# A change to a kernel

A Trainium2 kernel in Tile for eight cores. Each change is traced through the code before it is run; then its result is given, and at the end why.

## The inputs

From the reference program:

~~~python
kernel_name = 'mk_macaron_d1_jaxref_r8_c5fa5e'
_drawn_inputs = setup_float32
def setup_float32(seed: int=0):
    np.random.seed(seed)
    _w = jnp.asarray
    def _L0_attn_setup():
        import jax, jax.numpy as jnp
        import numpy as np
        import math
        T = 0.28
        EPS = 1e-06
        D_MODEL = 128
        N_HEADS = 16
        D_K = D_MODEL // N_HEADS
        def compute_radius(t, epsilon):
            raw = math.sqrt(4.0 * t * math.log(1.0 / epsilon))
            return max(int(math.ceil(raw * 2.0)), 1)
        RADIUS = compute_radius(T, EPS)
        WIN = RADIUS + 1
        key = jax.random.key(0)
        ks = jax.random.split(key, 5)
        B, S = (2, 512)
        x = jax.random.normal(ks[0], (B, S, D_MODEL), dtype=jnp.float32)
        scale = 1.0 / math.sqrt(D_MODEL)
        Wq = jax.random.normal(ks[1], (D_MODEL, D_MODEL), dtype=jnp.float32) * scale
        Wk = jax.random.normal(ks[2], (D_MODEL, D_MODEL), dtype=jnp.float32) * scale
        Wv = jax.random.normal(ks[3], (D_MODEL, D_MODEL), dtype=jnp.float32) * scale
        Wo = jax.random.normal(ks[4], (D_MODEL, D_MODEL), dtype=jnp.float32) * scale
        return {'x': x, 'Wq': Wq, 'Wk': Wk, 'Wv': Wv, 'Wo': Wo}
    _L0_attn_in = _L0_attn_setup()
    def _L0_ffn_setup():
        import jax, jax.numpy as jnp
        import numpy as np
        D = 128
        H = 512
        E = 8
        K = 2
        B, S = (4, 256)
        key = jax.random.key(0)
        ks = jax.random.split(key, 8)
        def lin(k, fan_in, shape):
            bound = 1.0 / np.sqrt(fan_in)
            return jax.random.uniform(k, shape, jnp.float32, -bound, bound)
        return {'x': jax.random.normal(ks[0], (B, S, D), jnp.float32), 'Wg': lin(ks[1], D, (D, E)), 'bg': lin(ks[2], D, (E,)), 'W1': lin(ks[3], D, (E, D, H)), 'b1': lin(ks[4], D, (E, H)), 'W2': lin(ks[5], H, (E, H, D)), 'b2': lin(ks[6], H, (E, D))}
    _L0_ffn_in = _L0_ffn_setup()
    _d = {'L0_attn_x': _L0_attn_in['x'], 'L0_attn_Wq': _L0_attn_in['Wq'], 'L0_attn_Wk': _L0_attn_in['Wk'], 'L0_attn_Wv': _L0_attn_in['Wv'], 'L0_attn_Wo': _L0_attn_in['Wo'], 'L0_ffn_Wg': _L0_ffn_in['Wg'], 'L0_ffn_bg': _L0_ffn_in['bg'], 'L0_ffn_W1': _L0_ffn_in['W1'], 'L0_ffn_b1': _L0_ffn_in['b1'], 'L0_ffn_W2': _L0_ffn_in['W2'], 'L0_ffn_b2': _L0_ffn_in['b2']}
    _x0 = _d['L0_attn_x']
    _d['L0_attn_x'] = jax.random.normal(jax.random.fold_in(jax.random.key(0), 1), (32, 256, 128), dtype=_x0.dtype)
    del _x0
    return _d
def setup_float32(seed=0):
    import zlib
    import numpy as np
    out = dict(_drawn_inputs(seed))
    spreads = {}
    factors = {'L0_ffn_bg': 4.247, 'L0_ffn_b1': 8.0, 'L0_ffn_b2': 6.171}
    for name, (base, spread) in spreads.items():
        noise = np.random.default_rng([zlib.crc32(name.encode()), seed]).standard_normal(out[name].shape)
        drawn = base * np.exp(spread * noise) if base else spread * noise
        out[name] = jnp.asarray(drawn.astype(out[name].dtype))
    for name, factor in factors.items():
        out[name] = (out[name] * factor).astype(out[name].dtype)
    return out
def setup_inputs():
    return {k: jnp.asarray(v).astype(jnp.bfloat16) for k, v in setup_float32(0).items()}
~~~

## The kernel

This version passes the check below.

~~~python
import numpy as np
import ml_dtypes
from contextlib import ExitStack
from concourse import mybir
import concourse.bass as bass
from concourse.ap import AP
F32 = mybir.dt.float32
BF = mybir.dt.bfloat16
AF = mybir.ActivationFunctionType
OP = mybir.AluOpType
AX = mybir.AxisListType
NE, H, D, W = 8, 512, 128, 9
G, T, P = 4, 2, 128
S = 256
EPS = 1e-5
INV2T = 1.0 / (2.0 * 0.28)
FIRST = (-1, -1, 0.5, 1, 2.5, 3)
REST = (3, 3.5, 4, 4.5, 6, 7.5, 9.5, 10, 10.5, 11)
ATTN = (2, 3, 4.5, 5, 5.5, 8, 11, 12, 12.5, 13, 13.5, 14, 14.5, 15, 15.5, 16.5, 17, 18, 19.5, 20, 20.5, 22, 23.5, 24)
HOLD = (1, 3)
def input_shard_spec():
    return {"L0_attn_x": (("core_a", "core_b", "hbm"), None, None)}
def _consts():
    bf = ml_dtypes.bfloat16
    d = np.arange(128)
    sel = np.zeros((128, 2, 32), np.float32)
    selt = np.zeros((128, 8, 128), np.float32)
    for c in range(8):
        sel[d, c % 2, 16 * (c % 2) + d // 8] = 1.0
        selt[16 * c + d // 8, c, d] = 1.0
    mask = np.zeros((128, W, 8), np.float32)
    for j in range(W):
        for t in range(8):
            if t + j < 8:
                mask[0:16, j, t] = -1e30
    rest = np.concatenate([sel.reshape(128, 64), mask.reshape(128, 72), selt.reshape(128, 1024)], 1)
    return np.eye(128, dtype=np.float32).astype(bf), rest.astype(bf)
def kernel(tc, ins, outs):
    nc = tc.nc
    id_np, rest_np = _consts()
    id_d, rest_d = nc.inline_tensor(id_np, name="c_id"), nc.inline_tensor(rest_np, name="c_rest")
    with ExitStack() as es:
        cst = es.enter_context(tc.sbuf_pool(name="cst", bufs=1))
        wk = es.enter_context(tc.sbuf_pool(name="wk", bufs=2))
        xtp = es.enter_context(tc.sbuf_pool(name="xtp", bufs=5))
        gk = es.enter_context(tc.sbuf_pool(name="gk", bufs=3))
        bk = es.enter_context(tc.sbuf_pool(name="bk", bufs=5))
        hp = es.enter_context(tc.sbuf_pool(name="hp", bufs=6))
        ph = es.enter_context(tc.psum_pool(name="ph", bufs=3))
        py = es.enter_context(tc.psum_pool(name="py", bufs=2))
        pf = es.enter_context(tc.psum_pool(name="pf", bufs=1))
        pa = es.enter_context(tc.psum_pool(name="pa", bufs=2))
        nc.scalar.preload_act_table(AF.Gelu)
        warm = cst.tile([P, 512], BF, name="warm")
        nc.vector.memset(warm[:], 0.0)
        mhalf = cst.tile([P, 3 * T], F32, name="mhalf")
        nc.vector.memset(mhalf[:], -0.5)
        x0 = cst.tile([P, T, D], BF, name="x0")
        x123 = cst.tile([P, G - 1, T, D], BF, name="x123")
        xs = [x0[:]] + [x123[:, g] for g in range(G - 1)]
        xv = ins["L0_attn_x"][:, :, :].flatten_outer_dims().rearrange("(g p t) d -> p g t d", g=G, p=P)
        w1r = cst.tile([P, NE, H], BF, name="w1r")
        w1b = cst.tile([P, NE, H], BF, name="w1b")
        w1f = cst.tile([P, NE, H], BF, name="w1f")
        w2 = cst.tile([P, NE, 4, D], BF, name="w2")
        ident = cst.tile([P, P], BF, name="ident")
        rest = cst.tile([P, 64 + 72 + 1024], BF, name="rest")
        sel = rest[:, 0:64].rearrange("p (c j) -> p c j", c=2)
        mask = rest[:, 64:136].rearrange("p (c j) -> p c j", c=W)
        selt = rest[:, 136:1160].rearrange("p (c j) -> p c j", c=8)
        wgr = cst.tile([P, NE], BF, name="wgr")
        wgb = cst.tile([P, NE], BF, name="wgb")
        wgh = cst.tile([P, NE], BF, name="wgh")
        wgl = cst.tile([P, NE], BF, name="wgl")
        b2f = cst.tile([P, 3, T, D], BF, name="b2f")
        wqkvo = [cst.tile([P, D], BF, name=n) for n in ("Wq", "Wk", "Wv", "Wo")]
        wq, wk_, wv, wo = wqkvo
        W1, W2 = ins["L0_ffn_W1"], ins["L0_ffn_W2"]
        nc.gpsimd.dma_start(out=w1f[127:128, :, :], in_=ins["L0_ffn_b1"][:, :].rearrange("(o e) h -> o e h", o=1))
        nc.vector.memset(wgl[:], 0.0)
        nc.gpsimd.dma_start(out=wgh[127:128, :], in_=ins["L0_ffn_bg"][:].rearrange("(o e) -> o e", o=1))
        nc.sync.dma_start(out=x0[:], in_=xv[:, 0])
        nc.scalar.dma_start(out=ident[:], in_=id_d[:, :])
        nc.scalar.dma_start(out=wgr[:], in_=ins["L0_ffn_Wg"][:, :])
        nc.scalar.dma_start(out=wgb[:], in_=ins["L0_ffn_Wg"][127, :].partition_broadcast(P))
        for i, (lo, n) in enumerate(((0, 1), (1, 1), (2, 2), (4, 2), (6, 2))):
            hi = lo + n
            nc.sync.dma_start(out=w1r[:, lo:hi], in_=W1[lo:hi, :, :].rearrange("e d h -> d e h"))
            nc.sync.dma_start(out=w1b[:, lo:hi], in_=W1[lo:hi, 127, :].partition_broadcast(P))
            nc.sync.dma_start(out=w2[:, lo:hi], in_=W2[lo:hi, :, :].rearrange("e (p c) d -> p e c d", c=4))
            if i == 2:
                nc.sync.dma_start(out=x123[:], in_=xv[:, 1:G])
        for n, w_ in zip(("Wq", "Wk", "Wv", "Wo"), wqkvo):
            nc.sync.dma_start(out=w_[:], in_=ins["L0_attn_" + n][:, :])
        nc.sync.dma_start(out=rest[:], in_=rest_d[:, :])
        def load_b2():
            nc.gpsimd.memset(b2f[:], 0.0)
            for i in range(3):
                for t in range(T):
                    r0 = 8 * (T * i + t)
                    nc.gpsimd.dma_start(out=b2f[r0:r0 + 8, i, t, :], in_=ins["L0_ffn_b2"][:, :])
        xnf = []
        kvpad = []
        gtp = []
        for g in range(G):
            xn = cst.tile([P, T, D], BF, name=f"xnf{g}")
            nc.vector.memset(xn[:, :, 127:128], 1.0)
            xnf.append(xn)
            k = cst.tile([P, 2, 264], BF, name=f"kp{g}")
            v = cst.tile([P, 264], BF, name=f"vp{g}")
            nc.vector.memset(k[:, 0, 0:8], 0.0)
            nc.vector.memset(v[:, 0:8], 0.0)
            kvpad.append((k, v))
        for i in range(2):
            gp = cst.tile([P, P], BF, name=f"gtp{i}")
            nc.vector.memset(gp[:], 0.0)
            gtp.append(gp)
        def win(tile_, off, *dims):
            a = tile_[:, off:off + 1]
            return AP(a.tensor, a.offset, [list(a.ap[0])] + [list(d_) for d_ in dims])
        wgd = cst.tile([P, NE], F32, name="wgd")
        def fold_wg():
            nc.vector.tensor_tensor(wgd[:], wgr[:], wgb[:], op=OP.subtract)
            nc.vector.tensor_copy(wgh[0:127, :], wgd[0:127, :])
            nc.vector.tensor_tensor(wgl[0:127, :], wgd[0:127, :], wgh[0:127, :], op=OP.subtract)
        folded = set()
        def fold_w1(e):
            if e not in folded:
                folded.add(e)
                nc.vector.tensor_tensor(w1f[0:127, e], w1r[0:127, e], w1b[0:127, e], op=OP.subtract)
        rs_i = []
        def layernorm(x, tag, xn, nd, pool, mid=None):
            st = wk.tile([P, T, 6], F32, name="st" + tag)
            mv = wk.tile([P, T, 2], F32, name="mv" + tag)
            for t in range(T):
                nc.vector.bn_stats(st[:, t, :], x[:, t, :])
            for t in range(T):
                nc.vector.bn_aggr(mv[:, t, :], st[:, t, :])
            ve = wk.tile([P, T], F32, name="ve" + tag)
            nc.vector.tensor_scalar(ve[:], mv[:, :, 1], EPS, None, op0=OP.add)
            rs = wk.tile([P, T], F32, name="rs" + tag)
            rs_i.append(nc.gpsimd.tensor_tensor(rs[:], ve[:], mhalf[:, 0:T], op=OP.pow).ins)
            if mid is not None:
                mid()
            yield
            for t in range(T):
                nc.vector.tensor_scalar(xn[:, t, 0:nd], x[:, t, 0:nd], mv[:, t, 0:1], rs[:, t:t + 1],
                                        op0=OP.subtract, op1=OP.mult)
            return pool.tile([P, T, P], BF, name="pt", tag="pf" if pool is pf else "pa")
        def ffn_norm(x, g, mid=None):
            pt = yield from layernorm(x, "f", xnf[g], D - 1, pf, mid)
            yield
            for t in range(T):
                nc.tensor.transpose(pt[:, t, :], xnf[g][:, t, :], ident[:])
            xnT = xtp.tile([P, T, P], BF, name="xnT")
            state["first"] = nc.vector.tensor_copy(xnT[:], pt[:]).ins
            return xnT
        gcount = [0]
        def ffn_gates(xl, xnTs, idx):
            n = len(xl)
            nt = n * T
            pl = pf.tile([P, nt, NE], F32, name="pl", tag="pf")
            for t in range(nt):
                for i in range(2):
                    nc.tensor.matmul(pl[:, t, :], lhsT=xnTs[t // T][:, t % T, :], rhs=(wgh, wgl)[i][:],
                                     start=(i == 0), stop=(i == 1))
            lg0 = gk.tile([P, nt, NE], F32, name="lg0")
            nc.vector.tensor_copy(lg0[:], pl[:])
            top = gk.tile([P, nt, 8], F32, name="top")
            for t in range(nt):
                nc.vector.max(top[:, t, :], lg0[:, t, :])
            lg = gk.tile([P, nt, NE], F32, name="lg")
            nc.vector.tensor_tensor(lg[:], lg0[:], top[:, :, 0:1].to_broadcast([P, nt, NE]), op=OP.subtract)
            th = gk.tile([P, nt, NE], F32, name="th")
            nc.scalar.activation(th[:], lg[:], AF.Tanh, scale=0.5)
            ge = gk.tile([P, nt, NE], F32, name="ge")
            nc.vector.tensor_tensor(ge[:], lg0[:], top[:, :, 1:2].to_broadcast([P, nt, NE]), op=OP.is_ge)
            yield
            den = gk.tile([P, nt, NE], F32, name="den")
            nc.vector.tensor_scalar(den[:], th[:], -1.0, 1.0, op0=OP.mult, op1=OP.add)
            nc.vector.reciprocal(den[:], den[:])
            ex = gk.tile([P, nt, NE], F32, name="ex")
            nc.vector.scalar_tensor_tensor(ex[:], th[:], 1.0, den[:], op0=OP.add, op1=OP.mult)
            sm = gk.tile([P, nt], F32, name="sm")
            nc.vector.tensor_reduce(sm[:], ex[:], axis=AX.X, op=OP.add)
            nc.vector.reciprocal(sm[:], sm[:])
            gt = gk.tile([P, nt, NE], F32, name="gt")
            nc.vector.tensor_tensor(ge[:], ge[:], ex[:], op=OP.mult)
            nc.vector.scalar_tensor_tensor(gt[:], ge[:], 0.5, sm[:].unsqueeze(2).to_broadcast([P, nt, NE]),
                                           op0=OP.mult, op1=OP.mult)
            for i in range(n):
                gates[idx[i]] = gt[:, T * i:T * i + T, :]
            gtb = gtp[gcount[0] % 2]
            gcount[0] += 1
            nc.gpsimd.tensor_copy(gtb[:, 0:nt * NE], gt[:].rearrange("p t e -> p (t e)"))
            yield
            pg = pf.tile([P, P], BF, name="pg", tag="pf")
            nc.tensor.transpose(pg[:], gtb[:], ident[:])
            gT = gk.tile([P, P], BF, name="gT")
            nc.vector.tensor_copy(gT[:], pg[:])
            yield
            for i in range(n):
                pb = pf.tile([P, T, D], F32, name="pb", tag="pf")
                nc.tensor.matmul(pb[:].rearrange("p t d -> p (t d)"), lhsT=gT[:],
                                 rhs=b2f[:, i].rearrange("p t d -> p (t d)"), start=True, stop=True)
                base = bk.tile([P, T, D], F32, name="base")
                nc.vector.tensor_tensor(base[:], pb[:], xl[i], op=OP.add)
                bases[idx[i]] = base
                accumulate(idx[i])
                if i < n - 1:
                    yield
        state, gates, bases, xT, hTs, accs, p2s, result = {}, {}, {}, {}, {}, {}, {}, {}
        JOBS = [(i, (0, 1)) for i in range(2 * G - 1)] + [(2 * G - 1, (0,)), (2 * G - 1, (1,))]
        W1OPS, W2OPS = [], []
        for jb, (_, ts) in enumerate(JOBS):
            for e in range(NE):
                W1OPS += [(jb, e, h) for h in range(len(ts))]
                W2OPS += [(jb, e, t) for t in ts]
        def w1_op(jb, e, h):
            k, ts = JOBS[jb]
            n = len(ts)
            if h == 0:
                hTs[jb, e] = hp.tile([P, 4, n * P], BF, name="hT")
            p1 = ph.tile([P, 4 // n, n * P], F32, name="p1")
            src = xT[k][:, ts[0]:ts[0] + n, :].rearrange("d t p -> d (t p)")
            c0 = 4 // n * h
            for c in range(4 // n):
                nc.tensor.matmul(p1[:, c, :], lhsT=w1f[:, e].rearrange("d (m c) -> d m c", c=4)[:, :, c0 + c],
                                 rhs=src, start=True, stop=True)
            nc.scalar.activation(hTs[jb, e][:, c0:c0 + 4 // n, :], p1[:], AF.Gelu)
        pend = {}
        def accumulate(k):
            if k in bases:
                for tmp in pend.pop(k, []):
                    for i in range(2):
                        nc.gpsimd.tensor_tensor(bases[k][:], bases[k][:], tmp[:, i], op=OP.add)
        def w2_op(jb, e, t):
            k, ts = JOBS[jb]
            single = len(ts) == 1
            if t == ts[0] and (single or e % 2 == 0):
                p2s[jb] = py.tile([P, 2, T, D], F32, name="p2")
            p2 = p2s[jb]
            for c in range(4):
                nc.tensor.matmul(p2[:, e % 2, t, :], lhsT=hTs[jb, e][:, c, (t - ts[0]) * P:(t - ts[0] + 1) * P],
                                 rhs=w2[:, e, c, :], start=(c == 0), stop=(c == 3))
            last = e == NE - 1 and t == ts[-1]
            if last:
                res = cst.tile([P, len(ts), D], F32 if k < G else BF, name=f"res{jb}")
                result[jb] = res[:]
            if single:
                base = bases[k]
                nc.vector.scalar_tensor_tensor(res[:, 0, :] if last else base[:, t, :], p2[:, e % 2, t, :],
                                               gates[k][:, t, e:e + 1], base[:, t, :], op0=OP.mult, op1=OP.add)
            if single or e % 2 == 0 or t == 0:
                return last
            gv = gates[k].rearrange("p t e -> p e t")[:, e - 1:e + 1, :].unsqueeze(3).to_broadcast([P, 2, T, D])
            tmp = hp.tile([P, 2, T, D], F32, name="tmp")
            nc.vector.tensor_tensor(tmp[:], p2[:], gv, op=OP.mult)
            if not last:
                pend.setdefault(k, []).append(tmp)
                accumulate(k)
                return False
            base = bases[k]
            eng = nc.vector if k < G else nc.gpsimd
            eng.tensor_tensor(base[:], base[:], tmp[:, 0], op=OP.add)
            eng.tensor_tensor(res[:], base[:], tmp[:, 1], op=OP.add)
            return True
        def attn(x, g):
            xn = wk.tile([P, T, D], BF, name="xna")
            pt = yield from layernorm(x, "a", xn, D, pa)
            yield
            for t in range(T):
                nc.tensor.transpose(pt[:, t, :], xn[:, t, :], ident[:])
            xnT = wk.tile([P, P, T], BF, name="xnTa")
            nc.scalar.activation(xnT[:].rearrange("d p t -> d t p"), pt[:], AF.Copy)
            xf = xnT[:].rearrange("d p t -> d (p t)")
            k, v = kvpad[g]
            yield
            pq = pa.tile([P, 2, S], F32, name="pq", tag="pa")
            for i, w_ in enumerate((wk_, wq)):
                nc.tensor.matmul(pq[:, i, :], lhsT=w_[:], rhs=xf, start=True, stop=True)
            nc.vector.tensor_copy(k[:, :, 8:264], pq[:])
            yield
            pv = pa.tile([P, S], F32, name="pv", tag="pa")
            nc.tensor.matmul(pv[:], lhsT=wv[:], rhs=xf, start=True, stop=True)
            nc.scalar.activation(v[:, 8:264], pv[:], AF.Copy)
            yield
            q = k[:, 1, 8:264]
            prod = wk.tile([P, W, S], BF, name="prod")
            for eng, j0, jn in ((nc.gpsimd, 7, 2), (nc.vector, 0, 4), (nc.vector, 4, 3)):
                eng.tensor_tensor(prod[:, j0:j0 + jn, :], q.unsqueeze(1).to_broadcast([P, jn, S]),
                                  win(k[:, 0], j0, (1, jn), (1, S)), op=OP.mult)
            yield
            ps = pa.tile([P, W, 32], F32, name="ps", tag="pa")
            for par in range(2):
                for cg in range(4):
                    c = 2 * cg + par
                    nc.tensor.matmul(ps[32 * cg:32 * cg + 32, :, :], lhsT=sel[:, par, :],
                                     rhs=prod[:, :, c * 32:(c + 1) * 32], start=(par == 0), stop=(par == 1 and cg > 0))
            nc.tensor.matmul(ps[0:32, :, 0:8], lhsT=ident[:, 0:32], rhs=mask, start=False, stop=True)
            mx = wk.tile([P, 32], F32, name="mx")
            nc.vector.tensor_reduce(mx[:], ps[:].rearrange("p w t -> p t w"), axis=AX.X, op=OP.max)
            s = wk.tile([P, W, 32], F32, name="s")
            nc.vector.tensor_tensor(s[:], ps[:], mx[:].unsqueeze(1).to_broadcast([P, W, 32]), op=OP.subtract)
            state["hold"] = (state["now"] + HOLD[0], state["now"] + HOLD[1])
            ex = wk.tile([P, W, 32], BF, name="exa")
            nc.scalar.activation(ex[:], s[:], AF.Exp, scale=INV2T)
            yield
            sm = wk.tile([P, 32], F32, name="sma")
            nc.vector.tensor_reduce(sm[:], ex[:].rearrange("p w t -> p t w"), axis=AX.X, op=OP.add)
            nc.vector.reciprocal(sm[:], sm[:])
            ew = wk.tile([P, W, 32], BF, name="ew")
            nc.vector.tensor_tensor(ew[:], ex[:], sm[:].unsqueeze(1).to_broadcast([P, W, 32]), op=OP.mult)
            ev = wk.tile([P, W, S], BF, name="ev")
            for c in range(8):
                yield
                pe = pa.tile([P, W, 32], F32, name="pe", tag="pa")
                nc.tensor.matmul(pe[:], lhsT=selt[:, c, :], rhs=ew[:], start=True, stop=True)
                o_ = ev[:, :, 32 * c:32 * c + 32]
                vv = win(v, 32 * c, (1, W), (1, 32))
                if c in (1, 4):
                    es_ = wk.tile([P, W, 32], BF, name="es")
                    nc.scalar.activation(es_[:], pe[:], AF.Copy)
                    nc.gpsimd.tensor_tensor(o_, es_[:], vv, op=OP.mult)
                else:
                    nc.vector.tensor_tensor(o_, pe[:], vv, op=OP.mult)
            yield
            po = pa.tile([P, T, D], F32, name="po", tag="pa")
            for t in range(T):
                for j in range(W):
                    nc.tensor.matmul(po[:, t, :], lhsT=ev[:, j, :].rearrange("d (i t) -> d i t", t=T)[:, :, t],
                                     rhs=wo[:], start=(j == 0), stop=(j == W - 1))
                if t == 0:
                    yield
            x2 = cst.tile([P, T, D], F32, name=f"x2_{g}")
            nc.vector.tensor_tensor(x2[:], po[:], x, op=OP.add)
            xT[G + g] = yield from ffn_norm(x2[:], g)
            yield
            yield from ffn_gates([x2[:]], [xT[G + g]], [G + g])
        def prep_first():
            xT[0] = yield from ffn_norm(xs[0], 0, lambda: fold_w1(0))
            yield
            fold_wg()
            yield from ffn_gates(xs[0:1], [xT[0]], [0])
        def prep_rest():
            n = G - 1
            st = wk.tile([P, n * T, 6], F32, name="st3")
            mv = wk.tile([P, n * T, 2], F32, name="mv3")
            for t in range(n * T):
                nc.vector.bn_stats(st[:, t, :], x123[:, t // T, t % T, :])
            for t in range(n * T):
                nc.vector.bn_aggr(mv[:, t, :], st[:, t, :])
            ve = wk.tile([P, n * T], F32, name="ve3")
            nc.vector.tensor_scalar(ve[:], mv[:, :, 1], EPS, None, op0=OP.add)
            rs = wk.tile([P, n * T], F32, name="rs3")
            nc.gpsimd.tensor_tensor(rs[:], ve[:], mhalf[:], op=OP.pow)
            yield
            for t in range(n * T):
                nc.vector.tensor_scalar(xnf[1 + t // T][:, t % T, 0:D - 1], x123[:, t // T, t % T, 0:D - 1],
                                        mv[:, t, 0:1], rs[:, t:t + 1], op0=OP.subtract, op1=OP.mult)
            for g in range(1, G):
                yield
                pt = pf.tile([P, T, P], BF, name="pt", tag="pf")
                for t in range(T):
                    nc.tensor.transpose(pt[:, t, :], xnf[g][:, t, :], ident[:])
                xT[g] = xtp.tile([P, T, P], BF, name="xnT")
                nc.vector.tensor_copy(xT[g][:], pt[:])
            yield
            yield from ffn_gates(xs[1:], [xT[g] for g in range(1, G)], [1, 2, 3])
        def output(jb):
            k, ts = JOBS[jb]
            n, g = len(ts), k - G
            every = cst.tile([P, 8, n * D], BF, name=f"every{jb}")
            with tc.collective(replica_groups=[list(range(8))], shared_outs=[every[:]], sems=1) as cc:
                (recv,) = cc.sems
                cc.remote_dma_broadcast_einops(every[:], result[jb].rearrange("p t d -> p (t d)"), remote_sem=recv,
                                               repeat="R p f -> S p R f")
                cc.wait_inc(recv, 16, acquire=[every[:]])
            for h in range(2):
                nc.sync.dma_start(out=ov[g, :, 4 * h:4 * h + 4, ts[0]:ts[0] + n],
                                  in_=every[:, 4 * h:4 * h + 4, :].rearrange("p r (t d) -> p r t d", t=n))
        ov = outs[0][:, :, :].flatten_outer_dims().rearrange("(r g p t) d -> g p r t d", r=8, g=G, p=P)
        todo = []
        def launch(gen, dues):
            next(gen)
            todo.extend((due, gen) for due in dues)
        def run_due(now):
            for item in sorted([i_ for i_ in todo if i_[0] <= now], key=lambda i_: i_[0]):
                todo.remove(item)
                next(item[1], None)
        PE, DVE = mybir.EngineType.PE, mybir.EngineType.DVE
        state["hold"] = (-1, -1)
        w1_done = 0
        def next_w1():
            nonlocal w1_done
            w1_op(*W1OPS[w1_done])
            w1_done += 1
        def steps(lo, hi):
            for j in range(lo, hi):
                now = state["now"] = j / 2
                if j == 1:
                    with tc.issue_after(rs_i[0]):
                        load_b2()
                if j == 3:
                    launch(prep_rest(), REST)
                if j % 2 == 0 and j // 2 + 2 < NE:
                    for e in range(j // 2 + 1, j // 2 + 3):
                        fold_w1(e)
                run_due(now)
                if not state["hold"][0] <= now < state["hold"][1]:
                    lead = 4 if j < 8 else 6
                    for _ in range(2 if j % 2 == 0 or j < 2 else 1):
                        if w1_done < min(j + lead, len(W1OPS)):
                            next_w1()
                while w1_done < min(j + 2, len(W1OPS)):
                    next_w1()
                jb, e, t = W2OPS[j]
                if w2_op(jb, e, t):
                    if JOBS[jb][0] < G:
                        launch(attn(result[jb], jb), [now + 0.5 + d_ for d_ in ATTN])
                    else:
                        output(jb)
        with tc.manual_schedule(engines={PE, DVE}):
            pw = ph.tile([P, 512], F32, name="p1")
            for _ in range(11):
                nc.tensor.matmul(pw[:], lhsT=warm[:, 0:P], rhs=warm[:], start=True, stop=True)
            launch(prep_first(), FIRST)
            run_due(-1)
            steps(0, 4)
        with tc.manual_schedule(engines={DVE}):
            with tc.issue_after(state["first"]):
                steps(4, len(W2OPS))
~~~

## The check

Each version is built for the chip and then run in the instruction-level simulator with its race detector on. The run must end, and the outputs must be finite and agree with the reference within bounds. A version can fail by a data race, a semaphore race, a deadlock, NaN or inf, wrong values, a read of memory that it has not written, or a refusal by the build. The simulator fills memory that was never written with NaN and refuses most reads of bytes that still belong to an earlier tile. Tile gives a tile its slot at its first write; tiles of one tag take their slots in the order in which the code first writes them, while other ready work may be reordered; a deadlock over slots is found when the kernel is built. The race detector takes semaphore waits and drains, with what follows from them, as order. Queue order serves between TensorE's matmuls and transposes, except in the row-tile case below; on another engine it does not order a compute instruction's write after an earlier compute instruction's read, whatever the distance. It also counts as data races, when nothing orders them, two engines on one PSUM bank and 32-partition quadrant, reads included; two matmuls from different row tiles of one tiling mode into one bank and quadrant; and two Pool instructions in which different Q7 cores both read or both write the same 16 partitions, the cores being counted from each operand's start partition. A wait on an engine's compute instruction covers its earlier compute instructions. Most reads of SBUF or PSUM bytes last written under another tensor's name are refused, padding included.

## Change 1, to the kernel above

~~~diff
--- before.py
+++ after.py
@@ -76,17 +76,17 @@
         wqkvo = [cst.tile([P, D], BF, name=n) for n in ("Wq", "Wk", "Wv", "Wo")]
         wq, wk_, wv, wo = wqkvo
         W1, W2 = ins["L0_ffn_W1"], ins["L0_ffn_W2"]
+        nc.gpsimd.dma_start(out=ident[:], in_=id_d[:, :])
         nc.gpsimd.dma_start(out=w1f[127:128, :, :], in_=ins["L0_ffn_b1"][:, :].rearrange("(o e) h -> o e h", o=1))
         nc.vector.memset(wgl[:], 0.0)
+        nc.gpsimd.dma_start(out=wgr[:], in_=ins["L0_ffn_Wg"][:, :])
+        nc.gpsimd.dma_start(out=wgb[:], in_=ins["L0_ffn_Wg"][127, :].partition_broadcast(P))
         nc.gpsimd.dma_start(out=wgh[127:128, :], in_=ins["L0_ffn_bg"][:].rearrange("(o e) -> o e", o=1))
         nc.sync.dma_start(out=x0[:], in_=xv[:, 0])
-        nc.scalar.dma_start(out=ident[:], in_=id_d[:, :])
-        nc.scalar.dma_start(out=wgr[:], in_=ins["L0_ffn_Wg"][:, :])
-        nc.scalar.dma_start(out=wgb[:], in_=ins["L0_ffn_Wg"][127, :].partition_broadcast(P))
         for i, (lo, n) in enumerate(((0, 1), (1, 1), (2, 2), (4, 2), (6, 2))):
             hi = lo + n
             nc.sync.dma_start(out=w1r[:, lo:hi], in_=W1[lo:hi, :, :].rearrange("e d h -> d e h"))
-            nc.sync.dma_start(out=w1b[:, lo:hi], in_=W1[lo:hi, 127, :].partition_broadcast(P))
+            nc.scalar.dma_start(out=w1b[:, lo:hi], in_=W1[lo:hi, 127, :].partition_broadcast(P))
             nc.sync.dma_start(out=w2[:, lo:hi], in_=W2[lo:hi, :, :].rearrange("e (p c) d -> p e c d", c=4))
             if i == 2:
                 nc.sync.dma_start(out=x123[:], in_=xv[:, 1:G])
@@ -339,8 +339,8 @@
             yield from ffn_gates([x2[:]], [xT[G + g]], [G + g])
         def prep_first():
             xT[0] = yield from ffn_norm(xs[0], 0, lambda: fold_w1(0))
-            yield
             fold_wg()
+            yield
             yield from ffn_gates(xs[0:1], [xT[0]], [0])
         def prep_rest():
             n = G - 1
@@ -393,6 +393,7 @@
         w1_done = 0
         def next_w1():
             nonlocal w1_done
+            fold_w1(W1OPS[w1_done][1])
             w1_op(*W1OPS[w1_done])
             w1_done += 1
         def steps(lo, hi):
@@ -403,9 +404,8 @@
                         load_b2()
                 if j == 3:
                     launch(prep_rest(), REST)
-                if j % 2 == 0 and j // 2 + 2 < NE:
-                    for e in range(j // 2 + 1, j // 2 + 3):
-                        fold_w1(e)
+                if j % 2 == 0 and j // 2 + 1 < NE:
+                    fold_w1(j // 2 + 1)
                 run_due(now)
                 if not state["hold"][0] <= now < state["hold"][1]:
                     lead = 4 if j < 8 else 6
~~~

### Trace

1. The hunks, in order.
 - Setup DMAs: the loads of `ident`, `wgr` and `wgb` move from `nc.scalar` to `nc.gpsimd`, around the `w1f` row and `wgh` row loads.
 - Loop over expert chunks: the five `w1b` loads move from `nc.sync` to `nc.scalar`.
 - `prep_first`: `fold_wg()` goes before a `yield` instead of after it. It touches `wgr`, `wgb`, `wgd`, `wgh`, `wgl`.
 - `next_w1`: `fold_w1(W1OPS[w1_done][1])` is added before `w1_op`. It touches `w1f`, `w1r`, `w1b`.
 - `steps`: even `j` now folds one expert, `j // 2 + 1`, where two were folded. No shape, pool, tag or PSUM bank changes.

2. Are the moved loads legal on their new queues? `ident` is bf16 from a bf16 inline tensor, and `wgr` and `wgb` are bf16 tiles filled from bf16 inputs. None transposes. The Trainium skill's DMA page ties only the plain transpose to HWDGE, and only cast and accumulate to SWDGE. A plain copy can be issued from SP, ACT or GpSimd. `w1b` on `nc.scalar` is likewise a plain bf16 copy; its source repeats with partition step 0, and the same page allows a source to repeat. The destination `w1b[:, lo:hi]` names each element once, with 128 partitions in dim 0. This closes for legality.

3. Descriptor volume. SWDGE `ident` is 128 runs of 256 bytes; `wgr` is 128 runs of 16 bytes, and `wgb` the same. These are a few hundred descriptors. On ACT, the largest `w1b` load has 128 partitions and 2 experts with 1 KiB runs: 256 runs over 16 engines is 16 each, far below 65,535. Closed.

4. Do the loads keep their consumers ordered? `ident` is read first by `nc.tensor.transpose(pt[:, t, :], xnf[g][:, t, :], ident[:])`, traced in `prep_first` after the setup. `wgr` and `wgb` are read first in `fold_wg`, and `w1b` in `fold_w1`, all traced later than the loads. Tile derives a semaphore wait from each of these tile writes, so the change of queue changes which semaphore is awaited, not whether there is one.
 GpSimd now issues five setup loads plus six in `load_b2`, eleven in all, where there were eight. Tile has 8 DMA-SW processors, so some must carry two loads. Could one shared count be met by the wrong load? The HW side already carries more than eight: `nc.sync` issued 1 + 15 + 1 + 4 + 1 = 22. Tile assigns all these semaphores from its vector clock; nothing in the code sets them by hand. The printed lines leave no hand-made wait that could be confused, though how Tile reuses a DMA-SW lane is not printed. A small doubt remains here.

5. Is the write of `wgh` row 127 by DMA disjoint from the fold? The DMA writes `wgh[127:128, :]`; `fold_wg` writes `wgh[0:127, :]` and reads `wgh[0:127, :]` for `wgl`. Row 127 of `wgl` stays zero from `nc.vector.memset(wgl[:], 0.0)`, traced earlier on DVE. Rows 0 to 126 of `wgl` are written by that memset and then the fold, a WAW Tile tracks. All 128 rows of both are written before the gate matmul. Closed.

6. Does moving `fold_wg` change the number of resumptions? `launch` runs to the `yield` in `layernorm`. The first due at -1 runs the normalising writes and stops at the `yield` in `ffn_norm`. The second due at -1 does the transposes and the `xnT` copy, sets `state["first"]`, returns `xT[0]`, then runs `fold_wg()` and stops at the moved `yield`. The due at 0.5 enters `ffn_gates` and emits the logits matmuls. Then 1, 2.5 and 3 take its three remaining stages: gates, the `pg` transpose, the `base` add. The old code stopped at the same six points; only the three DVE instructions move ahead of the stop. `xT[0]` is assigned before `w1_op` reads it at j = 0. The `gates[0]` and `bases[0]` timing is unchanged.

7. Could that earlier place hang the manual DVE order? DVE now waits for `wgr` and `wgb` right after the `xnT` copy, before `fold_w1(1)`. Those loads are first writes of bufs=1 tiles and depend on nothing from DVE or PE. GpSimd also runs the `rs` pow, which needs DVE's `ve`; `ve` precedes `fold_wg` in DVE order, so a load queued behind pow still proceeds. `load_b2` is held behind `rs_i[0]`, which is that same pow. No cycle forms.

8. Is every `w1f[:, e]` folded before its matmul in trace order? `W1OPS` of job 0 puts expert e at ops 2e and 2e+1.
 - `launch(prep_first(), FIRST)` folds expert 0 through `mid()`.
 - j = 0: fold 1; ops 0 and 1 (e = 0).
 - j = 1: ops 2 and 3 (e = 1), lead bound 5.
 - j = 2: fold 2; ops 4 and 5.
 - j = 3: one op, 6, e = 3; expert 3 is not folded yet by `steps`, but `fold_w1(W1OPS[w1_done][1])` folds it just ahead.
 - j = 4: expert 3 is in `folded`; op 7, bound 8.
 - j = 5: op 8, `next_w1` folds 4. j = 7: op 10, folds 5.
 - j = 8: ops 11 and 12, the second folds 6. j = 10: ops 14 and 15, e = 7, folds 7.
 - j = 12: `fold_w1(7)` is a no-op. Later jobs find every expert in the set.
 The suspicion that dropping the second fold leaves a NaN read is closed by the added line in `next_w1`. Its index is safe because both callers test `w1_done` against `len(W1OPS)`, and element [1] of `(jb, e, h)` is e.

9. Row 127 of `w1f` comes from the `b1` load, traced before everything. Rows 0 to 126 come from the fold. The `w1r` and `w1b` chunks are loaded whole per expert range, so expert 7 lies in chunk (6, 2). No unwritten bytes are read.

10. Do the later folds form a cycle between DVE and PE? At j = 3, DVE order is `prep_rest` statistics, fold 3, then the `w2_op` product. PE order is `w1_op` 6, then the `w2_op` matmuls. Fold 3 waits only for loads. The statistics wait for `x123`, a load on `nc.sync`, with no dependence on PE; the pow on GpSimd follows them. At j = 8, fold 6 stands after the `run_due` work and before op 12. That work's PE instructions were traced earlier on PE as well. Every edge still runs forward in trace order. In the second block, `issue_after(state["first"])` adds edges from a DVE copy already traced; folds 4 to 7 there run on DVE and are merely later.

11. Does ACT stall for ever on its new `w1b` loads? They are first writes of their bytes and wait for no compute; activations behind them wait for work traced earlier. Slots of `p1`, `hT`, `p2` and tag `pf` are first written in the same order as before, since folds allocate no tile.

12. Weighing: values are unchanged, because the same subtractions feed the same matmuls. The riskiest new access is the read of `w1f[:, 3]` by op 6 at j = 3, which now precedes its scheduled fold; the line `fold_w1(W1OPS[w1_done][1])` closes it. The DMA-SW lane reuse in step 4 is a residual doubt with no printed line against it. The forecast is a pass.

Verdict before the run: it passes the check (chance of passing: 92 in 100).

### Result

The version passed the check.

## Why change 1 passed

A near version read memory that it had not written, or went out of bounds:

~~~text
concourse.bass_interp.WorkerFailure: Worker process crashed during simulation: 1 (exit code 1), 2 (exit code 1), 3 (exit code 1), 4 (exit code 1), 5 (exit code 1), 6 (exit code 1), 7 (exit code 1), 8 (exit code 1)
Worker 1 raised RuntimeError: Attempt to read data for sbuf tensor w1f_133 (id: 12) accessed memory that's partially uninitialized
(The other workers' errors are in this exception's `raised`, and on stderr.)
~~~

From that version to this one:

~~~diff
--- before.py
+++ after.py
@@ -394,4 +394,5 @@
         def next_w1():
             nonlocal w1_done
+            fold_w1(W1OPS[w1_done][1])
             w1_op(*W1OPS[w1_done])
             w1_done += 1
~~~

The place that could most easily have broken is the order of expert folds against the W1 matmuls. `steps` now folds one expert per even `j`, `fold_w1(j // 2 + 1)`, while the lead of 4 lets `w1_op` run ahead. In job 0, expert e takes ops 2e and 2e+1. Ops 0 and 1 run at `j` = 0, 2 and 3 at `j` = 1, 4 and 5 at `j` = 2, and op 6, expert 3, at `j` = 3. The scheduled fold of expert 3 comes only at `j` = 4. `fold_w1(W1OPS[w1_done][1])` in `next_w1` folds it just ahead, and the `folded` set makes the later call a no-op.

The near version differs only by lacking that line, and its run stopped on `w1f_133` "partially uninitialized". That fits the code: the `b1` load had written row 127, but rows 0 to 126 of expert 3 were unwritten when op 6 read them. The message does not name the expert; by the count above, op 6 is the first W1 matmul traced before its fold, so expert 3 comes first.

The deciding rule comes from the code and the message: Tile can order a read only behind a write already traced, and the simulator refuses a plain matmul's read of unwritten bytes. The moved loads and `fold_wg()` still precede their readers in the trace.

On a chip. No chip run of this version is shown, and a pass in the simulator leaves that open.

The trace in hindsight. The forecast was right. Step 8 decided it: its trip-by-trip count places op 6 at `j` = 3 ahead of the fold at `j` = 4 and closes it with the added line, which the near version's message bears out. Recounted, the ops at `j` = 5, 7, 8 and 10 also agree with the code, as do the 22 sync loads of the version before (17 here, with the five `w1b` loads moved) and the 11 GpSimd loads of this one. One phrase in step 9 is false: the `b1` load is not "traced before everything", since the `warm` and `mhalf` memsets and now the `ident` load are traced before it. It still precedes every reader of `w1f`, so the step's conclusion stands. Step 4 left open how Tile reuses DMA-SW lanes, which rests on unprinted builder lines; the pass settles it for the simulator's check of this version only.

To carry over. When a change spaces out the preparation of weights while their consumers run ahead by a lead, count by hand the trip at which each consumer first reads a slice against the trip that prepares it, and find the line that prepares it on demand.
